# A change to a kernel

A Trainium2 kernel in raw Bass. Each change is traced through the code before it is run; then its result is given, and at the end why.

## The inputs

From the reference program:

~~~python
kernel_name = 'mk_cond_resid_d2_seqx_r4_274de9'
~~~

The reference program's inputs, by name, type and shape:

~~~text
x: float32 [4, 512, 512]
cond_2048: float32 [4, 512]
L0_cond_rms_weight: float32 [512]
L0_cond_Wk: float32 [512, 512]
L0_cond_Wo: float32 [512, 512]
L0_cond_ln_gamma: float32 [512]
L0_cond_ln_beta: float32 [512]
L1_cond_ada_w: float32 [512, 3072]
L1_cond_ada_b: float32 [3072]
L1_cond_qkv_w: float32 [512, 6144]
L1_cond_qkv_b: float32 [6144]
L1_cond_out_w: float32 [2048, 512]
L1_cond_out_b: float32 [512]
L1_cond_ffn_w1: float32 [512, 2048]
L1_cond_ffn_b1: float32 [2048]
L1_cond_ffn_w2: float32 [2048, 512]
L1_cond_ffn_b2: float32 [512]
~~~

## The kernel

This version passes the check below. Parts that the changes do not touch are left out, as marked.

~~~python
from contextlib import ExitStack
import concourse.bass as bass
from concourse import mybir
F32 = mybir.dt.float32
F32R = mybir.dt.float32r
ACT = mybir.ActivationFunctionType
ALU = mybir.AluOpType
AX_X = mybir.AxisListType.X
P = 128
B = 4
S = 512
D = 512
KT = D // P
TT = S // P
H = 16
DH = 128
HG = 4
G = H // HG
MLP = 2048
JG = MLP // 512
NBLK = 8
PB = S // NBLK // TT
SCALE = float(DH) ** -0.5
EPS = 1e-6
HI, LO = 0, 1
MQ, MK, MV, MO = 0, 1, 2, 3
PAIRS = ((HI, HI), (HI, LO), (LO, HI))
SLOTS = B * HG
def group_order(first, last):
    steps = [("X", 0, k) for k in range(KT)] if first else []
    steps += [("K", 0, 0, KT), ("Q", 0, 0, KT)] + [("V", 0, j) for j in range(TT)]
    steps += [("S", 0, t) for t in range(TT)]
    for n in range(SLOTS):
        b, more = n // HG, n < SLOTS - 1
        if more:
            steps += [("K", n + 1, 0, 4), ("C", n, 0), ("Q", n + 1, 0, 2), ("C", n, 1),
                      ("Q", n + 1, 2, 4), ("C", n, 2), ("C", n, 3)]
        else:
            steps += [("C", n, j) for j in range(TT)]
        if n % HG == 0 and n:
            steps += [("V", b, j) for j in range(TT)] + [("Y", b - 1, i) for i in range(TT)]
        if first and n % HG == 2 and b < B - 1:
            steps += [("X", b + 1, k) for k in range(KT)]
        if last and n >= SLOTS - 2:
            steps += [("X", n - SLOTS + 2, k) for k in range(KT)]
        if more:
            steps += [("D", n, 0), ("S", n + 1, 0), ("S", n + 1, 1), ("D", n, 1), ("D", n, 2),
                      ("S", n + 1, 2), ("S", n + 1, 3), ("D", n, 3)]
        else:
            steps += [("D", n, j) for j in range(TT)]
    return steps + [("Y", B - 1, i) for i in range(TT)]
def mlp_order():
    steps = [("H", 0, j) for j in range(4)]
    for u in range(B * JG):
        if u + 1 in (2, 3):
            steps += [("X", u + 1, k) for k in range(KT)]
        if u + 1 < B * JG:
            steps += [("H", u + 1, j) for j in range(4)]
        steps += [("Z", u, i) for i in range(TT)]
    return steps
def after(tiles, extra):
    out = []
    for t in tiles:
        out.append(t)
        out += extra.get(t, [])
    assert len(out) == len(tiles) + sum(map(len, extra.values()))
    return out
class Plan:
    def __init__(self, order):
        self.order = order
        self.done = []
        for s in order:
            if s[0] in "KQ":
                if s[3] == KT:
                    self.done.append((s[0], s[1]))
            elif s[0] == "D":
                if s[2] == TT - 1:
                    self.done.append(("O", s[1]))
            else:
                self.done.append(s)
        m_tiles = [t for t in self.done if t[0] in "XKQVOYZ"]
        self.at = {t: n for n, t in enumerate(m_tiles)}
        self.tiles = len(m_tiles)
        self.hi_at = {t: n for n, t in enumerate(t for t in m_tiles if t[0] not in "YZ")}
        self.his = len(self.hi_at)
        assert self.tiles % 4 == 0
FIRST, MIDDLE, LAST, MLP_PLAN = (Plan(group_order(True, False)), Plan(group_order(False, False)),
                                 Plan(group_order(False, True)), Plan(mlp_order()))
NS = SLOTS * TT
def plan_of(g):
    return MIDDLE if not isinstance(g, int) else FIRST if g == 0 else LAST if g == G - 1 else MIDDLE
def m_base(g):
    return 0 if isinstance(g, int) and g == 0 else MIDDLE.tiles * g + (FIRST.tiles - MIDDLE.tiles)
def hi_base(g):
    return 0 if isinstance(g, int) and g == 0 else MIDDLE.his * g + (FIRST.his - MIDDLE.his)
M_MLP = m_base(G - 1) + LAST.tiles
HI_MLP = hi_base(G - 1) + LAST.his
FIRST_EXTRA = {}
for _b in range(1, B):
    _p = _b - 1
    for _i in range(TT):
        FIRST_EXTRA[("V", _p, _i)] = [("sum", _b, _i)]
    if _p == 0:
        FIRST_EXTRA[("K", 1)] = [("aff", _b, 0)]
        FIRST_EXTRA[("Q", 1)] = [("aff", _b, 1)]
        FIRST_EXTRA[("O", 0)] = [("aff", _b, 2)]
        FIRST_EXTRA[("K", 2)] = [("aff", _b, 3)]
        FIRST_EXTRA[("O", 1)] = [("hat", _b, 0), ("hat", _b, 1)]
        FIRST_EXTRA[("K", 3)] = [("hat", _b, 2), ("hat", _b, 3)]
    else:
        for _i in range(TT):
            FIRST_EXTRA[("Y", _p - 1, _i)] = [("aff", _b, _i)]
        FIRST_EXTRA[("K", HG * _p + 2)] = [("hat", _b, 0), ("hat", _b, 1)]
        FIRST_EXTRA[("K", HG * _p + 3)] = [("hat", _b, 2), ("hat", _b, 3)]
LAST_EXTRA = {}
for _b in range(2):
    _n = HG * (_b + 1)
    LAST_EXTRA[("O", _n)] = [("res", _b, 0)]
    LAST_EXTRA[("K", _n + 2)] = [("res", _b, 1)]
    LAST_EXTRA[("O", _n + 1)] = [("res", _b, 2)]
    LAST_EXTRA[("K", _n + 3)] = [("res", _b, 3)]
    LAST_EXTRA[("O", _n + 2)] = [("hat", _b, 0), ("hat", _b, 1)]
    LAST_EXTRA[("K", _n + 4)] = [("hat", _b, 2), ("hat", _b, 3)]
MLP_EXTRA = {}
for _b in (2, 3):
    for _i in range(TT):
        MLP_EXTRA[("H", _b - 1, _i)] = [("res", _b, _i)]
        MLP_EXTRA[("Z", _b - 2, _i)] = [("hat", _b, _i)]
def build(nc, x, cond, rms_w, Wk, Wo, gamma, beta, ada_w, ada_b, qkv_w, qkv_b, out_w, out_b,
          ffn_w1, ffn_b1, ffn_w2, ffn_b2, out):
    ctx = ExitStack()
    with ctx:
        def sb(name, shape, dt=F32, stack=ctx):
            return stack.enter_context(nc.sbuf_tensor(name, shape, dt))
        def sem(name):
            return ctx.enter_context(nc.semaphore(name))
        x_mid = nc.dram_tensor("x_mid", (B, S, D), F32, kind="Internal").ap()
        xx_mid = nc.dram_tensor("xx_mid", (B, S, D), F32, kind="Internal").ap()
        xT_mid = [nc.dram_tensor(f"xT_mid{n}", (B, P, 2 * KT * S), F32, kind="Internal").ap() for n in range(2)]
        proj_mid = nc.dram_tensor("proj_mid", (B, D), F32, kind="Internal").ap()
        ada_mid = nc.dram_tensor("ada_mid", (B, 6 * D), F32, kind="Internal").ap()
        acc = sb("acc", [P, B * TT, D])
        W = sb("W", [P, 4, 2, 4, 512], F32R)
        raw = sb("raw", [P, 4, 512])
        prob = sb("prob", [P, TT, S])
        wide = sb("wide", [P, 2, D])
        proj = sb("proj", [P, D])
        ident = sb("ident", [P, P])
        cols = sb("cols", [P, 64])
        group_cols = sb("group_cols", [P, 12])
        ada_cols = sb("ada_cols", [P, 4, KT, B])
        neg_max = sb("neg_max", [P, TT])
        row_sum = sb("row_sum", [P, TT])
        row_inv = sb("row_inv", [P, TT])
        stats = sb("stats", [P, TT, 6])
        mean_var = sb("mean_var", [P, TT, 2])
        rstd = sb("rstd", [P, TT])
        minus_half = sb("minus_half", [P, TT])
        start = ExitStack()
        ada_raw = sb("ada_raw", [P, 4, KT, 512], stack=start)
        start.close()
        xT = sb("xT", [P, 2, 2, KT, S], F32R)
        start = ExitStack()
        WkT = sb("WkT", [P, KT, D], stack=start)
# ... lines 165 to 181 left out
        V = sb("V", [P, 2, TT, 512], F32R)
        probT = sb("probT", [P, 2, TT, S], F32R)
        later = ExitStack()
        O = sb("O", [P, 2, HG, S], F32R, stack=later)
        later.close()
        xx_in = sb("xx_in", [P, 2, TT, D])
        QK = sb("QK", [P, 2, 2, S], F32R)
        hid = [V, probT]
        cond_sb = proj[0:B, :]
        ps_s = ctx.enter_context(nc.psum_tensor("ps_s", [P, 2, 512], F32))
        ps_c = ctx.enter_context(nc.psum_tensor("ps_c", [P, 2, 512], F32))
        ps_m = ctx.enter_context(nc.psum_tensor("ps_m", [P, 4, 512], F32))
        adaT_bank = [ps_m[:, 3, :], ps_c[:, 0, :]]
        four = [ps_s[:, 0, :], ps_s[:, 1, :], ps_c[:, 0, :], ps_c[:, 1, :]]
        def f(ap):
            return ap.bitcast(F32)
        x_loaded = [sem(f"x_loaded{b}") for b in range(B)]
        small_loaded = sem("small_loaded")
# ... lines 200 to 236 left out
        ada_psum = sem("ada_psum")
        ada_sb = sem("ada_sb")
        adaT_psum = sem("adaT_psum")
        ada_cols_sb = sem("ada_cols_sb")
# ... lines 241 to 253 left out
        raw_loaded = sem("raw_loaded")
        raw_free = sem("raw_free")
        w_scaled = sem("w_scaled")
        w_hi = sem("w_hi")
        w_split = sem("w_split")
        m_done = sem("m_done")
        m_free = sem("m_free")
        hi_done = sem("hi_done")
        s_done = sem("s_done")
# ... lines 263 to 284 left out
        def rows(ap, b):
            return ap[b].rearrange("(p i) d -> p i d", i=TT)
        ada_v = ada_w.rearrange("(k p) (c n) -> c p k n", p=P, n=512)
        qkv_v = qkv_w.rearrange("(k p) (m g c) -> m g p k c", p=P, m=3, g=G)
        ow_v = out_w.rearrange("(g h p) n -> g p h n", g=G, p=P)
        w1_v = ffn_w1.rearrange("(k p) (g c) -> g p k c", p=P, g=JG)
        w2_v = ffn_w2.rearrange("(g h p) n -> g p h n", g=JG, p=P)
        def bcast(row, parts):
            return row.rearrange("(a n) -> a n", a=1).partition_broadcast(parts)
        def pick(view, g):
            if isinstance(g, int):
                return view[g]
            return view[bass.ds(g, 1)].rearrange("a p k c -> (a p) k c")
        def xT_tile(n):
            return f(xT[:, n].rearrange("p s k t -> p (s k t)"))
        def tiles(b):
            return slice(TT * b, TT * b + TT)
        FFN_AT = [(MV, MQ), (MK, MO), (MV, MQ), (MK, MO)]
        R_MLP = 4 * G
        first_raw = [raw, raw2, raw, raw2]
        ada_buf = [ada_raw[:, n] for n in range(4)] + [Wo_sb, WkT]
        def hat_tile(stage, b, i):
            if stage:
                return acc[:, TT * b + i, :]
            return (prob if b == 0 else raw)[:, i, :]
        block = ctx.enter_context(nc.Block())
        @block.sync
        def _(sp):
            def store_xT(n, b, m):
                sp.wait_ge(m_free, m)
                sp.dma_start(xT_mid[n][b], xT_tile(b % 2)).then_inc(xT_stored[b % 2], 16)
            def load_xT(src, b):
                sp.dma_start(xT_tile(b % 2), src[b]).then_inc(xT_loaded[b % 2], 16)
            def load_raw(src, g, r):
                sp.wait_ge(raw_free, r)
                sp.sem_inc(sp_waited, 1)
                sp.dma_start(raw[:, :, :], pick(src, g)).then_inc(raw_loaded, 16)
            def init_acc(b, row):
                for i in range(TT):
                    sp.dma_start(acc[:, TT * b + i, :], bcast(row, P)).then_inc(acc_init[b], 16)
# ... lines 325 to 344 left out
            for c in range(2, 6):
                if c == 4:
                    sp.wait_ge(raw_free, 1)
                    sp.wait_ge(raw_loaded, 32)
                    sp.dma_start(raw[:, :, :], pick(qkv_v[MQ], 0)).then_inc(raw_loaded, 16)
                sp.dma_start(ada_buf[c][:, :, :], ada_v[c]).then_inc(adaw_loaded[c], 16)
            def load_proj(b):
                sp.dma_start(proj[:, :], bcast(proj_mid[b], P)).then_inc(proj_loaded, 16)
# ... lines 353 to 355 left out
            load_proj(1)
            sp.wait_ge(raw_free, 2)
            sp.wait_ge(raw_loaded, 48)
            sp.dma_start(raw2[:, :, :], pick(ow_v, 0)).then_inc(raw_loaded, 16)
            for b in range(B):
# ... lines 361 to 365 left out
                if b == 0:
                    sp.wait_ge(ada_sb, 6)
                    sp.dma_start(ada_mid, ada[:, :]).then_inc(ada_stored, 16)
                sp.wait_ge(x_stored, 16 * (b + 1))
# ... lines 370 to 373 left out
            def group(g):
                plan, base = plan_of(g), m_base(g)
                last = plan is LAST
                def used(b):
                    sp.wait_ge(m_done, base + plan.at[("Q", HG * b + 3)] + 1)
                    sp.sem_inc(sp_waited, 1)
                if plan is not FIRST:
# ... lines 381 to 383 left out
                if last:
                    sp.wait_ge(ada_stored, 16)
                    for b in range(2):
                        sp.dma_start(wide[:, b, :], bcast(ada_mid[b, 2 * D:3 * D], P)).then_inc(wide_loaded[b], 16)
                    sp.wait_ge(raw_free, 4 * g + 4)
                    sp.dma_start(raw[:, :, :], rows(x_mid, 0)).then_inc(x_back, 16)
                    used(1)
# ... lines 391 to 412 left out
            def store_xx(b):
                sp.wait_ge(xx_done, TT * (b + 1))
                sp.dma_start(rows(xx_mid, b), raw[:, :, :]).then_inc(xx_stored, 16)
                sp.wait_ge(xx_stored, 16 * (b + 1))
            def load_gate(b, part):
                if part == 2:
                    sp.wait_ge(res_done, TT * (b - 1))
                elif b < 2:
                    sp.wait_ge(res_done, TT * B)
                else:
                    sp.wait_ge(fin_done, TT * (b - 1))
                sp.dma_start(wide[:, b % 2, :], bcast(ada_mid[b, part * D:(part + 1) * D], P)) \
                    .then_inc(wide_loaded[b % 2], 16)
# ... lines 426 to 429 left out
            for b in range(2):
                store_xT(1, b, m_base(G - 1) + LAST.at[("X", b, KT - 1)] + 1)
                init_acc(b, ffn_b2)
                if b == 0:
                    sp.wait_ge(raw_free, R_MLP + 2)
                    sp.dma_start(raw[:, :, :], rows(x_mid, 2)).then_inc(x_back, 16)
            store_xx(2)
# ... lines 437 to 467 left out
        def piece(mat, q):
            return (lambda t: t[:, :, P * q:P * q + P]) if mat in (MQ, MK) else (lambda t: t[:, q, :])
        @block.gpsimd
        def _(pool):
            step = [0]
            def link(ins):
                step[0] += 1
                ins.then_inc(const_step, 1)
                pool.wait_ge(const_step, step[0])
            def hold(semaphore, value):
                pool.wait_ge(semaphore, value)
                pool.sem_inc(pool_waited, 1)
# ... lines 480 to 495 left out
            def split(mat, dst, q, r, scale, src_of):
                at = piece(mat, q)
                src, hi, lo = at(src_of), at(W[:, dst, HI]), at(W[:, dst, LO])
                if scale != 1.0:
                    nc.gpsimd.tensor_scalar(src, src, scale, 1.0, ALU.mult, ALU.mult).then_inc(w_scaled, 1)
                    hold(w_scaled, r - 2 + q + 1)
                nc.gpsimd.tensor_scalar(hi, src, 1.0, 1.0, ALU.mult, ALU.mult).then_inc(w_hi, 1)
                hold(w_hi, 4 * r + q + 1)
                nc.gpsimd.tensor_tensor(lo, src, f(hi), ALU.subtract).then_inc(w_split, 1)
            def split_pieces(mat, dst, r, pieces=range(4), scale=1.0, wait=None, src=raw):
                for q in pieces:
                    if q == 0:
                        hold(raw_loaded, 16 * (r + 1))
                    if wait is not None:
                        wait(q)
                    split(mat, dst, q, r, scale, src)
                    if q == 3:
                        hold(w_split, 4 * (r + 1))
                        pool.sem_inc(raw_free, 1)
            def inverse_std(call):
                pool.wait_ge(var_ready, call + 1)
                nc.gpsimd.tensor_scalar(rstd[:, :], mean_var[:, :, 1], 1.0, EPS, ALU.mult, ALU.add).then_inc(var_eps, 1)
                pool.wait_ge(var_eps, call + 1)
                nc.gpsimd.tensor_tensor(rstd[:, :], rstd[:, :], minus_half[:, :], ALU.pow).then_inc(rstd_ready, 1)
            def add_beta(b):
                for i in range(TT):
                    pool.wait_ge(sum_done, TT * b + i + 1)
                    nc.gpsimd.tensor_tensor(acc[:, TT * b + i, :], acc[:, TT * b + i, :], wide[:, 1, :],
                                            ALU.add).then_inc(xb_done, 1)
            def add_xx(b):
                pool.wait_ge(x_back, 16 * (b + 1))
                for i in range(TT):
                    pool.wait_ge(res_done, TT * b + i + 1)
                    nc.gpsimd.tensor_tensor(raw[:, i, :], raw[:, i, :], acc[:, TT * b + i, :],
                                            ALU.add).then_inc(xx_done, 1)
# ... lines 531 to 542 left out
            def normalise(g, n):
                for t in range(TT):
                    hold(inv_done, NS * g + TT * n + t + 1)
                    nc.gpsimd.tensor_scalar(prob[:, t, :], prob[:, t, :], row_inv[:, t:t + 1], 1.0,
                                            ALU.mult, ALU.mult).then_inc(norm_done, 1)
            def group(g):
                plan, base = plan_of(g), m_base(g)
                last = plan is LAST
                def used(tile):
                    return lambda q: hold(m_done, base + plan.at[tile] + 1)
                def head_used(q):
                    hold(m_done, base + plan.at[("Q", 12 + q)] + 1)
                for n in range(SLOTS):
# ... lines 556 to 575 left out
                    elif n == 2:
                        split_pieces(MO, MO, 4 * g + 3, wait=lambda q: hold(m_done, base + 1))
                    if last and n in (7, 11):
                        add_xx(n // HG - 1)
                        inverse_std(2 * B + n // HG - 1)
                if last:
                    split_pieces(MO, MQ, 4 * g + 5, wait=lambda q: head_used(3))
                else:
                    split_pieces(MK, MK, 4 * g + 5, range(3, 4), wait=head_used)
# ... lines 585 to 589 left out
            for b in (2, 3):
                add_xx(b)
                inverse_std(2 * B + b)
            for jg in range(1, JG):
                split_pieces(MQ, FFN_AT[jg][0], R_MLP + 2 * jg,
                             wait=lambda q: pool.wait_ge(h_done, 4 * B * (jg - 1)) if jg > 1 else None)
                split_pieces(MO, FFN_AT[jg][1], R_MLP + 2 * jg + 1,
                             wait=lambda q: pool.wait_ge(m_done, M_MLP + MLP_PLAN.at[("Z", B * jg - B - 1, TT - 1)] + 1
                                                         if jg > 1 else M_MLP))
        def act_take(act, plan, m0, tile):
            act.wait_ge(m_done, m0 + plan.at[tile] + 1)
        @block.scalar
        def _(act):
# ... lines 603 to 613 left out
            def hi(dst, bank, bias):
                if bias is None:
                    nc.scalar.copy(dst, bank).then_inc(hi_done, 1)
                else:
                    nc.scalar.activation(dst, bank, ACT.Identity, bias=bias).then_inc(hi_done, 1)
            mods = [0]
            def modulate(stage, b, k, bank):
                if b >= 2 or stage:
                    act.wait_ge(xT_stored[b % 2], 16 * (b // 2 + 2 * stage))
                mods[0] += 1
                nc.scalar.activation(bank, bank, ACT.Identity, bias=ada_cols[:, 2 * stage, k, b:b + 1],
                                     scale=ada_cols[:, 2 * stage + 1, k, b:b + 1]).then_inc(x_mod, 1)
                act.wait_ge(x_mod, mods[0])
                hi(xT[:, b % 2, HI, k, :], bank, None)
            def group(g):
                plan, base = plan_of(g), m_base(g)
                if plan is not FIRST:
                    act.wait_ge(group_cols_set, g + 1)
                for tile in plan.done:
                    kind, n = tile[0], tile[1]
                    if tile in plan.hi_at:
                        act.wait_ge(m_done, base + plan.at[tile] + 1)
                    bank = ps_m[:, plan.at[tile] % 4, :] if tile in plan.at else None
                    h = n % HG
                    if tile == ("K", 0) and plan is FIRST:
                        act.wait_ge(group_cols_set, 1)
                    if kind == "X":
                        if plan is FIRST and n == 0 and tile[2] == 0:
                            act.wait_ge(ada_cols_sb, 2)
                        modulate(0 if plan is FIRST else 1, n, tile[2], bank)
                    elif kind == "K":
                        hi(QK[:, 1, HI, :], bank, group_cols[:, HG + h:HG + h + 1])
                    elif kind == "Q":
                        hi(QK[:, 0, HI, :], bank, group_cols[:, h:h + 1])
                    elif kind == "V":
                        hi(V[:, HI, tile[2], :], bank, None)
                    elif kind == "O":
                        if plan is FIRST and n == 0:
                            act.wait_ge(ada_stored, 16)
                        hi(O[:, HI, h, :], bank, group_cols[:, 2 * HG + h:2 * HG + h + 1])
                    elif kind == "S":
                        t = tile[2]
                        act.wait_ge(max_done, NS * g + TT * n + t + 1)
                        nc.scalar.activation(prob[:, t, :], ps_s[:, (TT * n + t) % 2, :], ACT.Exp,
                                             bias=neg_max[:, t:t + 1],
                                             accum_out=row_sum[:, t:t + 1]).then_inc(exp_done, 1)
                    elif kind == "C":
                        j = tile[2]
                        act.wait_ge(c_done, NS * g + TT * n + j + 1)
# ... lines 663 to 666 left out
            group(G - 1)
            for tile in MLP_PLAN.done:
                kind, u = tile[0], tile[1]
                if kind == "X":
                    act.wait_ge(m_done, M_MLP + MLP_PLAN.at[tile] + 1)
                    modulate(1, u, tile[2], ps_m[:, MLP_PLAN.at[tile] % 4, :])
                elif kind == "H":
                    j = tile[2]
                    n = 4 * u + j
# ... lines 676 to 682 left out
        def _(dve):
            count = [0]
            def link(ins):
                count[0] += 1
                ins.then_inc(dve_step, 1)
                dve.wait_ge(dve_step, count[0])
# ... lines 689 to 724 left out
                            r[:, 8:12].unsqueeze(2).to_broadcast([1, B, NBLK]), ALU.mult).then_inc(attn_row, 1)
            dve.wait_ge(attn_col, 1)
            link(v.tensor_copy(small[:, 5:6], ps_m[0:32, 1, 100:101]))
            v.tensor_scalar(small[:, 8:12], batch_mask[:, :], small[:, 5:6], None, ALU.mult).then_inc(attn_mask, 1)
            dve.wait_ge(att_psum, 1)
            dve.wait_ge(wT_psum, KT)
            v.tensor_copy(att_sb, ps_m[:, 1, 128:144]).then_inc(att_copied, 1)
            def add_ada(c):
                dve.wait_ge(ada_psum, c + 1)
                v.tensor_tensor(ada[:, 512 * c:512 * c + 512], ada[:, 512 * c:512 * c + 512],
                                four[c % 4][0:B, :], ALU.add).then_inc(ada_sb, 1)
            def ada_columns(half):
                dve.wait_ge(adaT_psum, half + 1)
                link(v.tensor_copy(ada_cols[:, 2 * half:2 * half + 2],
                                   adaT_bank[half][:, 0:32].rearrange("p (y k b) -> p y k b", y=2, k=KT)))
                v.tensor_scalar(ada_cols[:, 2 * half + 1], ada_cols[:, 2 * half + 1], 1.0, None,
                                ALU.add).then_inc(ada_cols_sb, 2 - half)
            def moments(src, i):
                link(v.bn_stats(stats[:, i, :], src))
                last = v.bn_aggr(mean_var[:, i, :], stats[:, i, :])
                if i < TT - 1:
                    link(last)
                else:
                    last.then_inc(var_ready, 1)
            def norm_step(stage, tile):
                kind, b, i = tile
                z, a = hat_tile(stage, b, i), acc[:, TT * b + i, :]
                mean, inv = mean_var[:, i, 0:1], rstd[:, i:i + 1]
                if kind == "sum":
                    if b == 0:
                        dve.wait_ge(proj_bc, 1)
                        src = ps_m[:, 0, :]
                    else:
                        if i == 0:
                            dve.wait_ge(proj_loaded, 16 * b)
                            if b == 1:
                                dve.wait_ge(raw_free, 4)
                            else:
                                dve.wait_ge(m_done, FIRST.at[("X", b - 1, KT - 1)] + 1)
                        src = proj[:, :]
                    v.tensor_tensor(z, a, src, ALU.add).then_inc(sum_done, 1)
                    dve.wait_ge(sum_done, TT * b + i + 1)
                    moments(z, i)
                elif kind == "aff":
                    if i == 0:
                        dve.wait_ge(rstd_ready, 2 * b + 1)
                        dve.wait_ge(affine_loaded, 32)
                    link(v.scalar_tensor_tensor(out=z, in0=z, scalar=mean, in1=wide[:, 0, :],
                                                op0=ALU.subtract, op1=ALU.mult))
                    dve.wait_ge(xb_done, TT * b + i + 1)
                    link(v.scalar_tensor_tensor(out=a, in0=z, scalar=inv, in1=a, op0=ALU.mult, op1=ALU.add))
                    if i == TT - 1:
                        dve.sem_inc(x_new, 1)
                    moments(a, i)
                elif kind == "res":
                    if i == 0:
                        dve.wait_ge(wide_loaded[b % 2], 16 * (b // 2 + 1))
                        dve.wait_ge(x_back, 16 * (b + 1))
                    link(v.tensor_tensor(a, a, wide[:, b % 2, :], ALU.mult))
                    v.tensor_tensor(a, a, raw[:, i, :], ALU.add).then_inc(res_done, 1)
                    dve.wait_ge(res_done, TT * b + i + 1)
                    moments(a, i)
                else:
                    if i == 0:
                        dve.wait_ge(rstd_ready, 2 * B + b + 1 if stage else 2 * b + 2)
                    if stage:
                        dve.wait_ge(xx_done, TT * b + i + 1)
                    v.tensor_scalar(z, a, mean, inv, ALU.subtract, ALU.mult).then_inc(hat_done, 1)
            dve.wait_ge(adab_loaded, 16)
            for kind in ("sum", "aff", "hat"):
                for i in range(TT):
                    norm_step(0, (kind, 0, i))
                if kind == "sum":
                    add_ada(0)
                    add_ada(1)
            ada_columns(0)
            def inverse(g, s):
                dve.wait_ge(exp_done, NS * g + s + 1)
                v.reciprocal(row_inv[:, s % TT:s % TT + 1], row_sum[:, s % TT:s % TT + 1]).then_inc(inv_done, 1)
            def lo(dst, hi_part, bank, bias):
                if bias is None:
                    v.tensor_tensor(dst, bank, f(hi_part), ALU.subtract).then_inc(m_free, 1)
                else:
                    v.scalar_tensor_tensor(out=dst, in0=bank, scalar=bias, in1=f(hi_part), op0=ALU.add,
                                           op1=ALU.subtract).then_inc(m_free, 1)
            def set_group_cols(g):
                at = slice(0, HG) if isinstance(g, int) and g == 0 else bass.ds(HG * g, HG)
                v.tensor_copy(group_cols[:, :].rearrange("p (m h) -> p m h", m=3),
                              cols[:, 0:3 * H].rearrange("p (m h) -> p m h", m=3)[:, :, at]) \
                    .then_inc(group_cols_set, 1)
                dve.wait_ge(group_cols_set, g + 1)
            def group(g):
                plan, base, his = plan_of(g), m_base(g), hi_base(g)
                extra = {FIRST: FIRST_EXTRA, LAST: LAST_EXTRA}.get(plan, {})
                set_group_cols(g)
                for tile in after(plan.done, extra):
                    kind, n = tile[0], tile[1]
                    bank = ps_m[:, plan.at[tile] % 4, :] if tile in plan.at else None
                    h = n % HG
                    if tile in plan.hi_at:
                        dve.wait_ge(hi_done, his + plan.hi_at[tile] + 1)
                    if kind == "X":
                        lo(xT[:, n % 2, LO, tile[2], :], xT[:, n % 2, HI, tile[2], :], bank, None)
                        if plan is FIRST and n == 0 and tile[2] == KT - 1:
                            add_ada(2)
                            add_ada(3)
                    elif kind == "K":
                        lo(QK[:, 1, LO, :], QK[:, 1, HI, :], bank, group_cols[:, HG + h:HG + h + 1])
                        if plan is FIRST and n == 0:
                            add_ada(4)
                            add_ada(5)
                    elif kind == "Q":
                        lo(QK[:, 0, LO, :], QK[:, 0, HI, :], bank, group_cols[:, h:h + 1])
                    elif kind == "V":
                        lo(V[:, LO, tile[2], :], V[:, HI, tile[2], :], bank, None)
                        if plan is FIRST and n == 0 and tile[2] == TT - 1:
                            ada_columns(1)
                    elif kind == "O":
                        lo(O[:, LO, h, :], O[:, HI, h, :], bank, group_cols[:, 2 * HG + h:2 * HG + h + 1])
                    elif kind == "Y":
                        at = TT * n + tile[2]
                        dve.wait_ge(m_done, base + plan.at[tile] + 1)
                        if plan is FIRST and tile[2] == 0:
                            dve.wait_ge(acc_init[n], 16 * TT)
                        v.tensor_tensor(acc[:, at, :], acc[:, at, :], bank, ALU.add).then_inc(m_free, 1)
                    elif kind == "S":
                        s = TT * n + tile[2]
                        dve.wait_ge(s_done, NS * g + s + 1)
                        v.tensor_reduce(neg_max[:, s % TT:s % TT + 1], ps_s[:, s % 2, :], axis=AX_X, op=ALU.max,
                                        negate=True).then_inc(max_done, 1)
                        if tile[2] >= 1:
                            inverse(g, s - 1)
                        if tile[2] == TT - 1:
                            inverse(g, s)
                    elif kind == "C":
                        j = tile[2]
                        dve.wait_ge(c_hi, NS * g + TT * n + j + 1)
                        v.tensor_tensor(probT[:, LO, j, :], ps_c[:, (TT * n + j) % 2, :], f(probT[:, HI, j, :]),
                                        ALU.subtract).then_inc(c_lo, 1)
                    else:
                        norm_step(0 if plan is FIRST else 1, tile)
            group(0)
            with dve.Fori(1, G - 1) as g:
                group(g)
            group(G - 1)
            for tile in after(MLP_PLAN.done, MLP_EXTRA):
                kind, u = tile[0], tile[1]
                bank = ps_m[:, MLP_PLAN.at[tile] % 4, :] if tile in MLP_PLAN.at else None
                if kind == "X":
                    dve.wait_ge(hi_done, HI_MLP + MLP_PLAN.hi_at[tile] + 1)
                    lo(xT[:, u % 2, LO, tile[2], :], xT[:, u % 2, HI, tile[2], :], bank, None)
                elif kind == "H":
                    j = tile[2]
                    n = 4 * u + j
# ... lines 879 to 881 left out
                    v.tensor_tensor(hid[u % 2][:, LO, j, :], prob[:, j, :], f(hid[u % 2][:, HI, j, :]),
                                    ALU.subtract).then_inc(h_lo, 1)
                elif kind == "Z":
                    b, i = u % B, tile[2]
                    a = acc[:, TT * b + i, :]
                    dve.wait_ge(m_done, M_MLP + MLP_PLAN.at[tile] + 1)
                    if u < B and i == 0:
                        dve.wait_ge(acc_init[b], 2 * 16 * TT)
                    v.tensor_tensor(a, a, bank, ALU.add).then_inc(m_free, 1)
                    if u >= B * JG - B:
                        dve.wait_ge(m_free, M_MLP + MLP_PLAN.at[tile] + 1)
                        if i == 0:
                            dve.wait_ge(wide_loaded[b % 2], 16 * (2 + b // 2 + 1))
# ... lines 895 to 900 left out
        def _(pe):
# ... lines 902 to 913 left out
            def transpose_weights(m):
                pe.wait_ge((wk_loaded, wo_loaded)[m], 16)
                for k in range(KT):
                    if m:
                        pe.wait_ge(wT_sb, k + 1)
                    for r in range(KT):
                        last = tr(four[k][:, P * r:P * r + P], (Wk_sb, Wo_sb)[m][:, r, P * k:P * k + P], ident[:, :])
                    last.then_inc(wT_psum, 1)
# ... lines 922 to 935 left out
            pe.wait_ge(attn_row, 1)
            mm(ps_m[0:32, 1, 100:101], small_row[:, 64:96], ones[:, 0:1], start=True, stop=True).then_inc(attn_col, 1)
            pe.wait_ge(attn_mask, 1)
            for k in range(KT):
                last = mm(ps_m[:, 1, 128 + B * k:128 + B * k + B], blocks[:, P * k:P * k + P], small[:, 8:12],
                          start=True, stop=True)
            last.then_inc(att_psum, 1)
            pe.wait_ge(att_copied, 1)
# ... lines 944 to 947 left out
            pe.wait_ge(proj_sb, 1)
            mm(ps_m[:, 0, :], ones[:, :], proj_rows[0:1, :], start=True, stop=True).then_inc(proj_bc, 1)
            def ada_chunk(c):
                pe.wait_ge(adaw_loaded[c], 16)
                if c >= 4:
                    pe.wait_ge(ada_sb, c - 3)
                for k in range(KT):
                    last = mm(four[c % 4][0:B, :], condT[:, k, :], ada_buf[c][:, k, :],
                              start=(k == 0), stop=(k == KT - 1))
                last.then_inc(ada_psum, 1)
            def ada_transpose(half):
                pe.wait_ge(ada_sb, 2 if half == 0 else 6)
                for y in range(2):
                    for k in range(KT):
                        at, part = 16 * y + B * k, 3 * half + y
                        last = tr(adaT_bank[half][:, at:at + B], ada[:, 512 * part + P * k:512 * part + P * k + P],
                                  ident[0:B, 0:B])
                last.then_inc(adaT_psum, 1)
            for c in range(3):
                ada_chunk(c)
            ada_transpose(0)
            ada_chunk(3)
            def product(out_ap, stationary, moving, k0, k1, last_k):
                for k in range(k0, k1):
                    for n, (a, c) in enumerate(PAIRS):
                        last = mm(out_ap, stationary(a, k), moving(c, k), start=(k == 0 and n == 0),
                                  stop=(k == last_k - 1 and n == len(PAIRS) - 1))
                return last
            def transpose_x(stage, b, k, bank):
                if k == 0:
                    pe.wait_ge(hat_done, TT * (B * stage + b + 1))
                for i in range(TT):
                    last = tr(bank[:, P * i:P * i + P], hat_tile(stage, b, i)[:, P * k:P * k + P], ident[:, :])
                last.then_inc(m_done, 1)
            def group(g):
                plan, base = plan_of(g), m_base(g)
                for s in plan.order:
                    kind, n = s[0], s[1]
                    b, h = n // HG, n % HG
                    xb = xT[:, (b if kind in "KQ" else n) % 2]
                    tile = ("O", n) if kind == "D" else (s[0], s[1]) if kind in "KQ" else s
                    if tile in plan.at:
                        m = plan.at[tile]
                        bank = ps_m[:, m % 4, :]
                        first = s[2] == 0 if kind in "KQD" else True
                        if first and m >= 4:
                            pe.wait_ge(m_free, base + m - 3)
                    if kind == "X":
                        if plan is FIRST and n == 0 and s[2] == 0:
                            pe.wait_ge(ada_cols_sb, 2)
                        transpose_x(0 if plan is FIRST else 1, n, s[2], bank)
                        if plan is FIRST and n == 0 and s[2] == KT - 1:
                            ada_chunk(4)
                            ada_chunk(5)
                    elif kind in "KQ":
                        if s[2] == 0 and h == 0 and kind == "K":
                            if plan is FIRST:
                                pe.wait_ge(m_free, plan.at[("X", b, KT - 1)] + 1)
                            else:
                                pe.wait_ge(xT_loaded[b % 2], 16 * (2 * (g - 1) + b // 2 + 1))
                        mat = MK if kind == "K" else MQ
                        if s[2] == 0 and b == 0:
                            pe.wait_ge(w_split, 16 * g + (4 if kind == "K" else 8) + h + 1)
                        last = product(bank, lambda a, k: W[:, mat, a, k, P * h:P * h + P],
                                       lambda c, k: xb[:, c, k, :], s[2], s[3], KT)
                        if s[3] == KT:
                            last.then_inc(m_done, 1)
                    elif kind == "V":
                        j = s[2]
                        product(bank, lambda a, k: xb[:, a, k, P * j:P * j + P],
                                lambda c, k: W[:, MV, c, k, :], 0, KT, KT).then_inc(m_done, 1)
                        if plan is FIRST and n == 0 and j == TT - 1:
                            ada_transpose(1)
                    elif kind == "Y":
                        i = s[2]
                        if i == 0:
                            pe.wait_ge(w_split, 16 * g + 16)
                            pe.wait_ge(m_free, base + plan.at[("O", HG * n + 3)] + 1)
                        product(bank, lambda a, k: O[:, a, k, P * i:P * i + P],
                                lambda c, k: W[:, MO, c, k, :], 0, HG, HG).then_inc(m_done, 1)
                    elif kind == "S":
                        t = s[2]
                        if t == 0:
                            pe.wait_ge(m_free, base + plan.at[("Q", n)] + 1)
                        if TT * n + t >= 2:
                            pe.wait_ge(exp_done, NS * g + TT * n + t - 1)
                        product(ps_s[:, (TT * n + t) % 2, :], lambda a, k: QK[:, 0, a, P * t:P * t + P],
                                lambda c, k: QK[:, 1, c, :], 0, 1, 1).then_inc(s_done, 1)
                    elif kind == "C":
                        j = s[2]
                        if j == 0:
                            if plan is FIRST and n == 0:
                                pe.wait_ge(ada_cols_sb, 3)
                            pe.wait_ge(norm_done, NS * g + TT * n + TT)
                        if TT * n + j >= 2:
                            pe.wait_ge(c_lo, NS * g + TT * n + j - 1)
                        for t in range(TT):
                            last = tr(ps_c[:, (TT * n + j) % 2, P * t:P * t + P], prob[:, t, P * j:P * j + P],
                                      ident[:, :])
                        last.then_inc(c_done, 1)
                    elif kind == "D":
                        j = s[2]
                        if j == 0 and h == 0:
                            pe.wait_ge(m_free, base + plan.at[("V", b, TT - 1)] + 1)
                        pe.wait_ge(c_lo, NS * g + TT * n + j + 1)
                        last = product(bank, lambda a, k: V[:, a, k, P * h:P * h + P],
                                       lambda c, k: probT[:, c, k, :], j, j + 1, TT)
                        if j == TT - 1:
                            last.then_inc(m_done, 1)
                pe.wait_ge(m_free, base + plan.tiles)
            group(0)
            with pe.Fori(1, G - 1) as g:
                group(g)
            group(G - 1)
            for s in MLP_PLAN.order:
                kind, u = s[0], s[1]
                b, jg = u % B, u // B
                if s in MLP_PLAN.at:
                    m = MLP_PLAN.at[s]
                    bank = ps_m[:, m % 4, :]
                    if m >= 4:
                        pe.wait_ge(m_free, M_MLP + m - 3)
                if kind == "X":
                    transpose_x(1, u, s[2], bank)
                elif kind == "H":
                    j = s[2]
                    n = 4 * u + j
                    w1 = FFN_AT[jg][0]
                    if j == 0 and u < 2:
                        pe.wait_ge(m_free, m_base(G - 1) + LAST.at[("X", u, KT - 1)] + 1)
                    elif j == 0 and u < B:
                        pe.wait_ge(m_free, M_MLP + MLP_PLAN.at[("X", u, KT - 1)] + 1)
                    elif j == 0:
                        pe.wait_ge(xT_loaded[b % 2], 16 * (2 * (G - 1) + 2 * (jg - 1) + b // 2 + 1))
                    if b == 0:
                        pe.wait_ge(w_split, 4 * (R_MLP + 2 * jg) + j + 1)
                    if n >= 4:
                        pe.wait_ge(gelu_done, n - 3)
                    product(four[j], lambda a, k: W[:, w1, a, k, P * j:P * j + P],
                            lambda c, k: xT[:, b % 2, c, k, :], 0, KT, KT).then_inc(h_done, 1)
                else:
                    i = s[2]
                    w2 = FFN_AT[jg][1]
                    if i == 0:
                        pe.wait_ge(h_lo, 4 * u + 4)
                        if b == 0:
                            pe.wait_ge(w_split, 4 * (R_MLP + 2 * jg + 2))
                    product(bank, lambda a, k: hid[u % 2][:, a, k, P * i:P * i + P],
                            lambda c, k: W[:, w2, c, k, :], 0, 4, 4).then_inc(m_done, 1)
_INS = ["x", "cond_2048", "L0_cond_rms_weight", "L0_cond_Wk", "L0_cond_Wo", "L0_cond_ln_gamma", "L0_cond_ln_beta",
        "L1_cond_ada_w", "L1_cond_ada_b", "L1_cond_qkv_w", "L1_cond_qkv_b", "L1_cond_out_w", "L1_cond_out_b",
        "L1_cond_ffn_w1", "L1_cond_ffn_b1", "L1_cond_ffn_w2", "L1_cond_ffn_b2"]
def kernel(**inputs):
# ... lines 1101 to 1106 left out
    for name in _INS:
        a = _np.ascontiguousarray(inputs[name])
        arrays[f"in_{name}"] = a
        args.append(nc.dram_tensor(f"in_{name}", a.shape, _mybir.dt.from_np(a.dtype), kind="ExternalInput").ap())
    out = nc.dram_tensor("out_0", (B, S, D), F32, kind="ExternalOutput").ap()
    build(nc, *args, out)
    r = _run(nc, [arrays], core_ids=[0])
    return r.results[0]["out_0"]
~~~

## The check

Each version is built for the chip and then run in the instruction-level simulator with its race detector on. The run must end, and the outputs must be finite and agree with the reference within bounds. A version can fail by a data race, a semaphore race, a deadlock, NaN or inf, wrong values, a read of memory that it has not written, or a refusal by the build. The simulator fills memory that was never written with NaN and refuses most reads of bytes that still belong to an earlier tile.

## Change 1, to the kernel above

~~~diff
--- before.py
+++ after.py
@@ -28,35 +28,39 @@
 SLOTS = B * HG
 def group_order(first, last):
     steps = [("X", 0, k) for k in range(KT)] if first else []
-    steps += [("K", 0, 0, KT), ("Q", 0, 0, KT)] + [("V", 0, j) for j in range(TT)]
-    steps += [("S", 0, t) for t in range(TT)]
+    steps += [("K", 0, 0, KT), ("V", 0, 0), ("V", 0, 1), ("Q", 0, 0, KT), ("V", 0, 2), ("S", 0, 0), ("S", 0, 1),
+              ("V", 0, 3), ("S", 0, 2), ("S", 0, 3)]
     for n in range(SLOTS):
         b, more = n // HG, n < SLOTS - 1
+        if last and n >= SLOTS - 2:
+            steps += [("X", n - SLOTS + 2, k) for k in range(KT)]
         if more:
             steps += [("K", n + 1, 0, 4), ("C", n, 0), ("Q", n + 1, 0, 2), ("C", n, 1),
                       ("Q", n + 1, 2, 4), ("C", n, 2), ("C", n, 3)]
         else:
-            steps += [("C", n, j) for j in range(TT)]
+            steps += [("Y", b, 0, 0, HG - 1), ("Y", b, 1, 0, HG - 1), ("C", n, 0), ("C", n, 1),
+                      ("Y", b, 2, 0, HG - 1), ("C", n, 2), ("C", n, 3)]
         if n % HG == 0 and n:
-            steps += [("V", b, j) for j in range(TT)] + [("Y", b - 1, i) for i in range(TT)]
+            steps += [("V", b, j) for j in range(TT)] + [("Y", b - 1, i, 0, HG) for i in range(TT)]
         if first and n % HG == 2 and b < B - 1:
             steps += [("X", b + 1, k) for k in range(KT)]
-        if last and n >= SLOTS - 2:
-            steps += [("X", n - SLOTS + 2, k) for k in range(KT)]
         if more:
             steps += [("D", n, 0), ("S", n + 1, 0), ("S", n + 1, 1), ("D", n, 1), ("D", n, 2),
                       ("S", n + 1, 2), ("S", n + 1, 3), ("D", n, 3)]
         else:
             steps += [("D", n, j) for j in range(TT)]
-    return steps + [("Y", B - 1, i) for i in range(TT)]
+    return (steps + [("Y", B - 1, i, HG - 1, HG) for i in range(TT - 1)] + [("Y", B - 1, TT - 1, 0, HG)])
 def mlp_order():
-    steps = [("H", 0, j) for j in range(4)]
-    for u in range(B * JG):
-        if u + 1 in (2, 3):
-            steps += [("X", u + 1, k) for k in range(KT)]
-        if u + 1 < B * JG:
-            steps += [("H", u + 1, j) for j in range(4)]
-        steps += [("Z", u, i) for i in range(TT)]
+    def h(u):
+        return [("H", u, j) for j in range(4)]
+    def x(b):
+        return [("X", b, k) for k in range(KT)]
+    def z(u, i0=0, i1=TT):
+        return [("Z", u, i) for i in range(i0, i1)]
+    steps = h(0) + h(1) + z(0) + x(2) + z(1, 0, 2) + h(2) + z(1, 2, 3) + x(3) + z(1, 3, 4) + z(2, 0, 2)
+    steps += h(3) + z(2, 2, 4)
+    for u in range(3, B * JG):
+        steps += (h(u + 1) if u + 1 < B * JG else []) + z(u)
     return steps
 def after(tiles, extra):
     out = []
@@ -73,6 +77,9 @@
             if s[0] in "KQ":
                 if s[3] == KT:
                     self.done.append((s[0], s[1]))
+            elif s[0] == "Y":
+                if s[4] == HG:
+                    self.done.append(s[:3])
             elif s[0] == "D":
                 if s[2] == TT - 1:
                     self.done.append(("O", s[1]))
@@ -98,8 +105,9 @@
 FIRST_EXTRA = {}
 for _b in range(1, B):
     _p = _b - 1
-    for _i in range(TT):
-        FIRST_EXTRA[("V", _p, _i)] = [("sum", _b, _i)]
+    for _i, _t in enumerate([("V", 0, 0), ("V", 0, 1), ("Q", 0), ("V", 0, 2)] if _p == 0 else
+                            [("V", _p, _j) for _j in range(TT)]):
+        FIRST_EXTRA[_t] = [("sum", _b, _i)]
     if _p == 0:
         FIRST_EXTRA[("K", 1)] = [("aff", _b, 0)]
         FIRST_EXTRA[("Q", 1)] = [("aff", _b, 1)]
@@ -122,10 +130,11 @@
     LAST_EXTRA[("O", _n + 2)] = [("hat", _b, 0), ("hat", _b, 1)]
     LAST_EXTRA[("K", _n + 4)] = [("hat", _b, 2), ("hat", _b, 3)]
 MLP_EXTRA = {}
-for _b in (2, 3):
-    for _i in range(TT):
-        MLP_EXTRA[("H", _b - 1, _i)] = [("res", _b, _i)]
-        MLP_EXTRA[("Z", _b - 2, _i)] = [("hat", _b, _i)]
+for _i in range(TT):
+    MLP_EXTRA[("H", 1, _i)] = [("res", 2, _i)]
+    MLP_EXTRA[(("Z", 1, 0), ("Z", 1, 1), ("H", 2, 0), ("H", 2, 1))[_i]] = [("res", 3, _i)]
+MLP_EXTRA[("Z", 0, 0)] = [("hat", 2, _i) for _i in range(TT)]
+MLP_EXTRA[("H", 2, 3)] = [("hat", 3, _i) for _i in range(TT)]
 def build(nc, x, cond, rms_w, Wk, Wo, gamma, beta, ada_w, ada_b, qkv_w, qkv_b, out_w, out_b,
           ffn_w1, ffn_b1, ffn_w2, ffn_b2, out):
     ctx = ExitStack()
@@ -758,7 +767,7 @@
                         if i == 0:
                             dve.wait_ge(proj_loaded, 16 * b)
                             if b == 1:
-                                dve.wait_ge(raw_free, 4)
+                                dve.wait_ge(raw_free, 3)
                             else:
                                 dve.wait_ge(m_done, FIRST.at[("X", b - 1, KT - 1)] + 1)
                         src = proj[:, :]
@@ -985,11 +994,11 @@
                     kind, n = s[0], s[1]
                     b, h = n // HG, n % HG
                     xb = xT[:, (b if kind in "KQ" else n) % 2]
-                    tile = ("O", n) if kind == "D" else (s[0], s[1]) if kind in "KQ" else s
+                    tile = ("O", n) if kind == "D" else s[:2] if kind in "KQ" else s[:3]
                     if tile in plan.at:
                         m = plan.at[tile]
                         bank = ps_m[:, m % 4, :]
-                        first = s[2] == 0 if kind in "KQD" else True
+                        first = s[2] == 0 if kind in "KQD" else s[3] == 0 if kind == "Y" else True
                         if first and m >= 4:
                             pe.wait_ge(m_free, base + m - 3)
                     if kind == "X":
@@ -1020,15 +1029,22 @@
                             ada_transpose(1)
                     elif kind == "Y":
                         i = s[2]
-                        if i == 0:
+                        if i == 0 and s[3] == 0:
                             pe.wait_ge(w_split, 16 * g + 16)
+                        if s[4] == HG:
                             pe.wait_ge(m_free, base + plan.at[("O", HG * n + 3)] + 1)
-                        product(bank, lambda a, k: O[:, a, k, P * i:P * i + P],
-                                lambda c, k: W[:, MO, c, k, :], 0, HG, HG).then_inc(m_done, 1)
+                        elif i == 0:
+                            pe.wait_ge(m_free, base + plan.at[("O", HG * n + 2)] + 1)
+                        last = product(bank, lambda a, k: O[:, a, k, P * i:P * i + P],
+                                       lambda c, k: W[:, MO, c, k, :], s[3], s[4], HG)
+                        if s[4] == HG:
+                            last.then_inc(m_done, 1)
                     elif kind == "S":
                         t = s[2]
                         if t == 0:
                             pe.wait_ge(m_free, base + plan.at[("Q", n)] + 1)
+                        if plan is FIRST and n == 0 and t == 0:
+                            pe.wait_ge(ada_sb, 6)
                         if TT * n + t >= 2:
                             pe.wait_ge(exp_done, NS * g + TT * n + t - 1)
                         product(ps_s[:, (TT * n + t) % 2, :], lambda a, k: QK[:, 0, a, P * t:P * t + P],
~~~

### Trace

1. Hunks in order.
 - `group_order`: opening becomes K0, V0, V1, Q0, V2, S0, S1, V3, S2, S3. LAST's X tiles move to the start of n=14 and n=15. Batch-3 Y tiles 0..2 split into heads 0..2, then head 3 (`ps_m`, `O`, `W[MO]`).
 - `mlp_order`: H, X and Z interleave differently for u=0..3 (`ps_m`, `xT`, `V`/`probT` as `hid`).
 - `Plan`: a Y tile is done when `s[4] == HG`.
 - `FIRST_EXTRA`: batch-1 sums follow V0, V1, Q0, V2.
 - `MLP_EXTRA`: res 3 and hat 2, 3 move.
 - DVE `sum`, b=1: `raw_free` 4 becomes 3.
 - PE: tile keys, `first`, Y waits, and a new `ada_sb` 6 wait before the first S.

2. Opening in FIRST: X0..3 take m=0..3, K0=4, V0=5, V1=6, Q0=7, V2=8, V3=9. V3 uses bank 1 and waits `m_free` 6, so tile 5 of the same bank is released. ACT and DVE walk `plan.done`, and `hi_at` and `at` come from the same list, so counts follow the new order. Does V start before its weights? `w_split, 16 * g + (4 if kind == "K" else 8) + h + 1` gives 5 at K0. Q is r=2 (the third raw load) and K is r=1, leaving V as r=0, whose four pieces are covered by count 5. Does V start before `xT`? K0 already waits for X(0,3) in `m_free`, or for `xT_loaded`. Closed.

3. S0 before V3: `ada_chunk(4)` and `(5)` write `four[0]`, `four[1]`, which are both `ps_s` banks. The old order passed `ada_transpose(1)`, with its `ada_sb` 6 wait, before S. The new order does not, but S0's `m_free` 8 wait (Q0's LO, which DVE issues after `add_ada(4)` and `add_ada(5)`) already puts S0 behind DVE's reads of those banks. The added `pe.wait_ge(ada_sb, 6)` states that order a second time. DVE reaches `add_ada(4)`, `add_ada(5)` at K0, before any sum or S, and PE issued both chunks before K0, so the wait is met. `ada_columns(1)` still follows V3, and C0 waits `ada_cols_sb` 3 before writing `ps_c`.

4. S/V cycle check: PE S2 waits `exp_done` 1. ACT's order is S0, S1, V3, S2, so exp 0 needs only `max_done` 1. DVE does that max before V3. S0 waits `m_free` 8 (Q0); K0 is index 4. No cycle.

5. `raw_free` 3: `hat_tile(0, 1, i)` is `raw[:, i, :]`. `first_raw = [raw, raw2, raw, raw2]` puts r=0 and r=2 in `raw`, r=3 in `raw2`. Pool raises `raw_free` to 3 only after `hold(w_split, 12)`, so its reads and scaling writes of `raw` are over. The r=2 DMA was held by `raw_loaded` 48. Could DVE rely on 4 for `raw2`? The sum touches `raw`, `acc`, `proj`, `stats`, `mean_var`, not `raw2`. The placement of `raw2` is partly left out; V0's LO write already preceded the old wait, so no printed line makes 4 necessary.

6. Sums: V0, V1, Q0, V2 give sums 0..3, all before S0 as before. `var_ready` 3 therefore still precedes K1's aff, which waits `rstd_ready` 3. Pool's `inverse_std` and normalise keep their relative dependencies.

7. Split Y at a MIDDLE group's end, T tiles with T % 4 == 0: K15=T-8, Q15=T-7, O14=T-6, O15=T-5, Y0..Y3=T-4..T-1. Banks are O15=3, Y0=0, Y1=1, Y2=2, Y3=3. Partial Y0 waits `m_free` T-7, releasing K15's bank 0; then `elif i == 0` waits T-5, so O14 LO exists. Y1 waits T-6, Y2 waits T-5. O15 waits T-8, satisfied without any Y. It writes bank 3, so no other `start` touches banks 0..2 while their sums are open. The Trainium skill's PSUM page says `first_mm` clears only its own bank and written quadrants; the open groups are thus undisturbed.

8. Final parts: Y0..2 run k=3 only, with `start` false and `stop` true at k=3; Y3 runs 0..4. Each waits for O15 in `m_free`, at T-4. Only these increment `m_done`, in done order. `W[MO]` is covered by `w_split` 16g+16 at partial Y0. The next group's MO split waits `m_done` base+1, after all the Y matmuls. PE reaches C15 after waiting for O14 LO; DVE and ACT can finish O14 since S15 was issued earlier. No cycle.

9. LAST: X0 before K15 writes `xT` buffer 0, last read by Q11. X1 follows Q15, the last reader of buffer 1, and ACT writes only after X1's `m_done`. The tensor engine page of the Trainium skill says matmuls complete in program order, so the reads are over. X1 takes T-9..T-6 (banks 3, 0, 1, 2); Y0 waits T-7, which releases X(1,1); Y1 T-6, Y2 T-5, and O15 T-8 releases X(1,0). Hat 0 ends at K8 and hat 1 at K12, before n=14.

10. MLP indices: Z0=0..3, X2=4..7, Z1,0..1=8,9, Z1,2=10, X3=11..14, Z1,3=15, Z2=16..19. X2 waits `hat_done` 28; DVE does hat 2 at Z(0,0), after res 2 at H1. PE has issued Z0 without needing a release, so hat 2 is reachable. Pool supplies `rstd_ready` 11 from `var_ready` of res(2,3). X3 waits `hat_done` 32 from H(2,3); PE issued H2 before X3. Res 3 ends at H(2,1), before hat 3. X3 k=3 waits `m_free` 11, Z(1,2), which DVE does after hat 3. No cycle.

11. `mean_var` and `rstd`: hat 2 consumes all four rows at Z(0,0), before res 3 rewrites them. Res 3 at Z(1,0) waits `wide_loaded[1]` 32 and `x_back` 64. `store_xx(2)` needs only `xx_done` 12, from res 2. The following SP lines, 437 to 467, are left out; the printed requirements hold before Z(1,0).

12. `hid` reuse: H2 overwrites `V` after Z0; H3 overwrites `probT` after Z(1,3); H4 comes after Z2. PE order makes each H result later than the old readers. H2 needs `m_free` 8, H3 needs 15, both met by the preceding X. ACT X2 and X3 wait `xT_stored` 48, whose stores depend only on LAST's X0 and X1. Z2 waits `acc_init[2]` 128; its SP line is unprinted, but its natural precondition, X2, precedes it.

13. Weighing: no certain fault appears. The riskiest new access is the early first S into `ps_s`, already ordered by its `m_free` 8 wait and again by `pe.wait_ge(ada_sb, 6)`; next the open Y banks, closed by O15 landing in bank 3. Remaining doubt lies in unprinted SP order and in `raw2`'s placement. The forecast is a pass.

Verdict before the run: it passes the check (chance of passing: 80 in 100).

### Result

The version passed the check.

## Why change 1 passed

A near version deadlocked:

~~~text
DeadlockException: Deadlock detected!
simulate(): machine quiescent with 27 timeline(s) still parked — deadlock:
  core 0 I-12238: parked on SemWait { wait: SyncWait { sync_type: semaphore, id: 175, ant_name: Some("m_free"), wait_mode: sem_ge_imm, wait_value: Some(337), wait_reg: None }, receive_overhead_ns: 12 }
  core 0 I-1689: parked on SemWait { wait: SyncWait { sync_type: semaphore, id: 191, ant_name: Some("res_done"), wait_mode: sem_ge_imm, wait_value: Some(9), wait_reg: None }, receive_overhead_ns: 35 }
[cut]
~~~

From that version to this one:

~~~diff
--- before.py
+++ after.py
@@ -33,4 +33,6 @@
     for n in range(SLOTS):
         b, more = n // HG, n < SLOTS - 1
+        if last and n >= SLOTS - 2:
+            steps += [("X", n - SLOTS + 2, k) for k in range(KT)]
         if more:
             steps += [("K", n + 1, 0, 4), ("C", n, 0), ("Q", n + 1, 0, 2), ("C", n, 1),
@@ -43,6 +45,4 @@
         if first and n % HG == 2 and b < B - 1:
             steps += [("X", b + 1, k) for k in range(KT)]
-        if last and n >= SLOTS - 2:
-            steps += [("X", n - SLOTS + 2, k) for k in range(KT)]
         if more:
             steps += [("D", n, 0), ("S", n + 1, 0), ("S", n + 1, 1), ("D", n, 1), ("D", n, 2),
~~~

The riskiest place is the end of LAST, where a partial `("Y", b, 0, 0, HG - 1)` opens a `ps_m` bank early. A tile's number, and so its `m_free` wait, comes from completion order, while PE issues in `order`. A split Y is numbered at its last part but waits at its first.

LAST has 88 tiles and `m_base(3)` is 256. In this version X1 takes 79 to 82, O15 83 and Y0 84. Partial Y0 waits `base + m - 3` = 337, which needs X(1,1), tile 80, released. The X lines now stand at the top of the loop body, so PE has issued X1 first. ACT and DVE can finish it without O15 or any Y.

The near version appended X1 after the partial Ys. The numbers of X1, O15 and Y0 are the same, so PE waited for 337 before issuing the X(1,1) that must raise it. The message shows that wait: `m_free`, `wait_value: Some(337)`. The wait on `res_done` 9 fits Pool in `add_xx(2)`, a likely consequence. The rule, from the code: a wait must not need a release of a tile that PE issues later. Before the change every Y was issued whole, and LAST's batch-3 Y tiles were issued after X1 and O15.

On a chip. No chip run of this version is shown, and a pass in the simulator leaves that open.

The trace in hindsight. The forecast was right. Step 9 decided it: "Y0 waits T-7, which releases X(1,1)", with X1 ahead of it; T=88 gives 337.

Step 5 is false in "The r=2 DMA was held by raw_loaded 48": that DMA waits for `raw_loaded` 32 and `raw_free` 1; 48 is Pool's hold for its completion. Step 12 is false in "stores depend only on LAST's X0 and X1": SP also waits for `raw_free` 18 (`R_MLP + 2`) before the store of b=1. Pool's r=17 split supplies it after Q15, so no cycle follows.

Steps 2 (V as r=0, by elimination), 5 (`raw2` placement), 11 and 12 (SP lines) rest partly on left-out lines; the pass settles them for the simulator only.

To carry over. When an accumulation is split so that its first part is issued earlier while its tile number still comes from its completion, recompute the bank-release wait and check that every tile it counts is issued before it on the same engine.
